# A change to a kernel

A Trainium2 kernel in raw Bass. Each change is traced through the code before it is run; then its result is given, and at the end why.

## The inputs

From the reference program:

~~~python
kernel_name = 'mk_prb_d2_jaxref_r8_c8ced8'
~~~

The reference program's inputs, by name, type and shape:

~~~text
L0_attn_x: float32 [2, 512, 256]
L0_attn_Wq: float32 [256, 128]
L0_attn_Wk: float32 [256, 128]
L0_attn_Wkg1: float32 [256, 16]
L0_attn_Wkg2: float32 [16, 128]
L0_attn_bkg2: float32 [128]
L0_attn_Wv: float32 [256, 256]
L0_attn_Wg: float32 [256, 256]
L0_attn_bg: float32 [256]
L0_attn_Wo: float32 [256, 256]
L0_attn_ln1_w: float32 [256]
L0_attn_ln2_w: float32 [256]
L0_attn_W1: float32 [256, 704]
L0_attn_W3: float32 [256, 704]
L0_attn_W2: float32 [704, 256]
L0_ffn_w_gate_up: float32 [2048, 256]
L0_ffn_w_proj: float32 [256, 1024]
L1_attn_w_qkv: float32 [256, 768]
L1_attn_b_qkv: float32 [768]
L1_attn_w_out: float32 [256, 256]
L1_attn_b_out: float32 [256]
L1_ffn_Wq: float32 [256, 256]
L1_ffn_Wk: float32 [256, 256]
L1_ffn_Wv: float32 [256, 256]
L1_ffn_Wo: float32 [256, 256]
L1_ffn_w_ln1: float32 [256]
L1_ffn_w_ln2: float32 [256]
L1_ffn_Wr: float32 [8, 256]
L1_ffn_Wg: float32 [8, 512, 256]
L1_ffn_Wu: float32 [8, 512, 256]
L1_ffn_Wd: float32 [8, 256, 512]
~~~

## The kernel

This version passes the check below. Parts that the changes do not touch are left out, as marked.

~~~python
import math
import numpy as np
import concourse.bass as bass
from concourse import mybir
from concourse.alu_op_type import AluOpType as ALU
F32 = mybir.dt.float32
F32R = mybir.dt.float32r
BF16 = mybir.dt.bfloat16
I32 = mybir.dt.int32
U32 = mybir.dt.uint32
ACT = mybir.ActivationFunctionType
AX = mybir.AxisListType
P = 128
D = 256
KC = D // P
CH = 512
NC = 2
TPC = CH // P
NT = NC * TPC
# ... lines 20 to 24 left out
SWO = [sum(SW[:i]) for i in range(6)]
SWH = sum(SW)
NE = 8
EI = 512
# ... lines 29 to 48 left out
BLOCKS = 2 * NC * CH // P + NE - 1
ROW = D + 2
EW = 3072
NWB = 4
NXG = 4
ROUTE = [("tri", P), ("ones", P), ("carry", NE * NT), ("blocks", BLOCKS), ("ln2", D)]
CONST = [("ident", P), ("sel", 8 * P), ("selt", 15 * H), ("rope", TPC * 8), ("iota", 8), ("one", 2), ("mask", P)]
class Tally:
    def __init__(self, sem, order):
        self.sem, self.order, self.n = sem, order, 0
    def tick(self, key):
        self.n += 1
        known = self.order.setdefault(key, self.n)
        assert known == self.n, (key, known, self.n)
        return self.sem, 1
    def upto(self, key):
        return self.sem, self.order.get(key, 1)
def build(nc, orders, w_pack, t_pack, c_pack, r_pack, e_pack, vec_pack, bias_pack, x_in, out):
    from contextlib import ExitStack
    ctx = ExitStack()
    with ctx:
        tallies = {}
        def tally(name):
            tallies[name] = Tally(ctx.enter_context(nc.semaphore(name)), orders.setdefault(name, {}))
            return tallies[name]
        def sem(name):
            return ctx.enter_context(nc.semaphore(name))
# ... lines 76 to 96 left out
        X = sb("X", [NT, D], F32)
        rows = sb("rows", [NT, ROW], F32)
        XN = rows[:, :, 0:D]
        XA = sb("XA", [NT, D], F32)
        XTh = sb("XTh", [KC, NC * CH], F32R)
        XTl = sb("XTl", [KC, NC * CH], F32R)
        x1_at = cursor[0]
        X1h = sb("X1h", [KC, NC * CH], F32R)
        X1l = sb("X1l", [KC, NC * CH], F32R)
        NSTG = 3
        stg = sb("stg", [NSTG, STG], F32)
        mlp_at = cursor[0]
# ... lines 109 to 116 left out
        i8 = sb("i8", [TPC, 8], U32)
        region = cursor[0]
        def plan(items, start):
            o, made = start, {}
            for name, shape, dt in items:
                made[name] = at(name, shape, dt, o)
                o += size(shape, dt)
                assert o <= limit, (name, o, limit)
            return made, o
        r0, o = plan([("VTh", [2, NC * CH], F32R), ("VTl", [2, NC * CH], F32R), ("U", [3, CH], F32),
                      ("S", [2, CH], F32), ("QS", [2, CH], F32)], region)
        ffw_at = o
        m0, o = plan([("wgu", [KC, 2048], F32R), ("wpr", [8, D], F32R)], o)
        m1, _ = plan([("w1h", [2, SWH], F32R), ("w1l", [2, SWH], F32R), ("w3h", [2, SWH], F32R),
                      ("w3l", [2, SWH], F32R)], ffw_at)
        qka_at = o
        m2, o = plan([("QT", [NC * CH], F32), ("KT", [NC * CH], F32), ("AT", [NC * CH], F32)], o)
        m3, _ = plan([("w2h", [6, D], F32R), ("w2l", [6, D], F32R)], qka_at)
# ... lines 135 to 139 left out
        m4, o = plan(names0 + [("sel", [8, P], F32R), ("selt", [15 * H], F32), ("KGh", [CH], F32R), ("KGl", [CH], F32R),
                      ("sq", [1, CH], F32), ("acc", [2, CH], F32)], o)
        m5, o1 = plan([("OT", [2, CH], F32), ("otok", [TPC, D], F32), ("cen", [TPC, D], F32)], proj_w_at)
        assert o1 <= o_w_at
        m6, o2 = plan([("wf", [2, CH], F32), ("wb", [CH], BF16), ("ab", [2, CH], BF16), ("sgn", [2, CH], BF16),
                       ("ms", [2, CH], BF16), ("wq", [2, CH], BF16)], o)
        L0 = {**r0, **m0, **m1, **m2, **m3, **m4, **m5, **m6}
        slot_at = [region + 32768, region]
        stacks = []
        for s in range(2):
            q, o = plan([(f"Qs{s}", [H, CH], BF16), (f"Ks{s}", [H, CH], BF16)], slot_at[s])
            stacks.append((q[f"Qs{s}"], q[f"Ks{s}"]))
        qkv_w, _ = plan([("qkv0h", [2 * 768], F32R), ("qkv0l", [2 * 768], F32R), ("qkv1h", [2 * 768], F32R),
                         ("qkv1l", [2 * 768], F32R)], slot_at[1])
# ... lines 154 to 160 stand in the diff
                        ("owner_i", [BLOCKS], I32), ("slot", [2, NT], F32), ("slot_i", [2, NT], U32)], o)
        l1a, _ = plan([("P3", [2, 3, 4, CH], BF16)], o)
# ... lines 163 to 170 stand in the diff
        moe.update(m)
        m, _ = plan([("wb3", [EW], F32)], region + 65536)
        moe.update(m)
        m, _ = plan([("wh", [2, 2, KC, EI], F32R), ("wl", [2, 2, KC, EI], F32R)], slot_at[1])
        moe.update(m)
        m, o = plan([("bsg", [2, EI], F32), ("bhm", [2, EI], F32), ("hT", [2, EI], F32), ("xh", [2, KC, P], F32R),
# ... lines 177 to 184 stand in the diff
            Wh[n], Wl[n] = L0[n + "h"], L0[n + "l"]
        for n in ("w1", "w3", "w2"):
            Wh[n], Wl[n] = L0[n + "h"], L0[n + "l"]
# ... lines 188 to 192 left out
            a = t[:]
            return a if len(a.shape) == 2 else a.rearrange("p a b -> p (a b)")
        def wv(t, n):
# ... lines 196 to 201 stand in the diff
        s_stg = [sem(f"stage{i}_loaded") for i in range(NSTG)]
        s_wf = [sem("ternary0_loaded"), sem("ternary1_loaded")]
# ... lines 204 to 216 stand in the diff
        mm = tally("products_done")
        w_split = tally("weights_split")
        xn_ready = tally("normed_ready")
# ... lines 220 to 222 left out
        dproj = tally("projection_taken")
# ... lines 224 to 263 left out
        blank_set = tally("blank_row_set")
# ... lines 265 to 269 left out
        bxh = tally("block_rows_high")
        bxl = tally("block_rows_low")
        bgate = tally("block_gate")
# ... lines 273 to 278 stand in the diff
            first[u] = len(steps)
            n = FF_STEPS if u[0] == "ff" else 6
            steps += [(u, m, n) for m in range(n)]
        def steps_of(u):
            return [s for s in range(len(steps)) if steps[s][0] == u]
        FF = [s for c in range(NC) for s in steps_of(("ff", c))]
        SWS = [s for c in range(NC) for s in steps_of(("sw", c))]
# ... lines 286 to 293 left out
        N_GLA = NC * H
        ff_slot = {4 + int(1.5 * s): s for s in FF}
        later = {11: [("ot", 0, 0)], 19: [("ot", 0, 1)], 35: [("ot", 1, 1)]}
# ... lines 297 to 310 left out
        ORDER = [("norm", 0, 0), ("norm", 0, 1), ("tr", 0), ("norm", 1, 0), ("norm", 1, 1), ("cast",), ("proj", 0), ("tr", 1),
                 ("z", 0)] + early(0) + [("e1", 0), ("proj", 1), ("sp", 0)] + early(1)
# ... lines 313 to 315 left out
        later[0] = [("sp", 1)]
        for c in range(NC):
# ... lines 318 to 320 left out
        for i in range(N_GLA + 4):
# ... lines 322 to 340 left out
            if i - 1 in ff_slot and ff_slot[i - 1] == FF[-1]:
                ORDER += [("out", s) for s in FF[-LAG:]] + [("ss", NC - 1)]
# ... lines 343 to 350 left out
        TAIL = [[("otok", 1, 0)], [("otok", 1, 1)], [("gn", 1, 0)], [("gn", 1, 1)], [("gn", 1, 2)], [("got", 1, 0)], [("got", 1, 1)],
                [("wo", 1, 0)], [("wo", 1, 1)], [("rms", 1, 0)], [("xat", 1, 0)], [("xat", 1, 1)],
                [("ln", 0, 1)], [("l1", 0, "x1", 0), ("l1", 0, "x1", 1)]]
# ... lines 354 to 368 left out
        ORDER += [("hm", SWS[-1])] + [("l1", 0, "xt", 0), ("l1", 0, "xt", 1)] + [("out", s) for s in SWS[-LAG:]]
        NORM_1 = [("ln", 1, 0), ("ln", 1, 1), ("l1", 1, "x1", 0), ("l1", 1, "x1", 1), ("l1", 1, "xt", 0), ("l1", 1, "xt", 1)]
# ... lines 371 to 373 left out
        N_TILES = 2 * NT
# ... lines 375 to 388 left out
        after = {}
        for n in range(4):
            a, c = branch(n)
            at0 = H * n + 21
            chain = [("at", n, 0), ("at", n, 1), ("wout", n, 0), ("wout", n, 1)]
# ... lines 394 to 428 left out
        for i in range(BLOCKS):
            if i + 1 < BLOCKS:
                ORDER += [("bx", i + 1), ("bw", i + 1, 0)]
            ORDER.append(("gu", i))
            if i + 1 < BLOCKS:
                ORDER.append(("bw", i + 1, 1))
            if i >= 1:
# ... lines 436 to 441 stand in the diff
            return 6 + i if last else 7
        def part3(u, part):
            return L1["P3"][:, u // TPC % 2, part, :, u % TPC * P:(u % TPC + 1) * P]
# ... lines 445 to 450 left out
        tri, ones_m = L1["route"][:, 0:P], L1["route"][:, P:2 * P]
        carry = L1["route"][:, 2 * P:2 * P + NE * NT]
        block_no = L1["route"][:, 2 * P + NE * NT:2 * P + NE * NT + BLOCKS]
        ln2_row = L1["route"][:, 2 * P + NE * NT + BLOCKS:2 * P + NE * NT + BLOCKS + D]
        def raw_half(i, half):
            return wb[i % NWB][:, half * KC * EI:(half + 1) * KC * EI].rearrange("p (k n) -> p k n", k=KC)
# ... lines 457 to 463 left out
        def _(sp):
            sp.dma_start(X[:, 0:TPC, :], x_in[0].rearrange("(t p) d -> p t d", p=P)).then_inc(s_x[0], 16)
# ... lines 466 to 473 left out
            sp.dma_start(X[:, TPC:NT, :], x_in[1].rearrange("(t p) d -> p t d", p=P)).then_inc(s_x[1], 16)
# ... lines 475 to 486 left out
                sp.dma_start(L0["wf"][:, i % 2, :], t_pack[:, p * CH:(p + 1) * CH]).then_inc(s_wf[i % 2], 16)
            for j in range(n0, LAST_JOB["qkv0"] + 1):
                load(j)
# ... lines 490 to 497 stand in the diff
                    sp.dma_start(pieces[PN[at_], pc].rearrange("(b r) t -> r b t", r=P), L1["P3"][:, at_ % 2, pc])\
                        .then_inc(s_pw[PN[at_]], 16)
# ... lines 500 to 511 left out
            for it in ORDER:
                if it[0] == "stk":
                    _, n, half, j, g = it
# ... lines 515 to 527 left out
            def block_weights(i):
                if i >= NWB:
                    sp.wait_ge(*by.upto(i - NWB))
                elif i == 0:
                    sp.wait_ge(*placed.upto("owner"))
                    sp.wait_ge(*mm.upto(("st", 3 * H - 1, 2)))
                elif i == 2:
                    sp.wait_ge(*w_split.upto(len(JOBS) - 1))
                elif i == 3:
                    sp.wait_ge(*pv.upto(QUADS - 1))
                e0 = sp.value_load(L1["owner_i"][0:1, i:i + 1], min_val=0, max_val=(NE - 1) * P)
# ... lines 539 to 568 stand in the diff
            def claim(b, who, key):
                if b in held:
                    pe.wait_ge(*held[b][0].upto(held[b][1]))
                held[b] = (who, key)
            def transposes(b, rows, n=TPC):
                for t in range(n):
                    last = nc.tensor.transpose(banks[b][:, t * P:(t + 1) * P], rows(t), ident[:])
# ... lines 576 to 608 left out
            def project(c):
                for k in range(KC):
                    pe.wait_ge(*lo.upto(("x1", 0, c, k)))
                for b, (w, n, col, who, key) in enumerate([
                        ("kg1", P, 0, lo, ("kg", 0, c)), ("q", P, 0, proj, ("q", c)), ("k", P, 0, dproj, ("k", c)),
# ... lines 614 to 618 left out
                for pr in range(2):
                    claim(5 + pr, dproj, ("g", c, pr))
# ... lines 621 to 625 left out
                claim(7, dproj, ("z", c))
# ... lines 627 to 637 left out
            def mlp_in(s, gb, ub):
                (kind, c), m, n = steps[s]
                for b, gate, who in ((gb, True, sgr), (ub, False, hmr)):
# ... lines 641 to 643 left out
                    if kind == "ff":
# ... lines 645 to 651 left out
            def mlp_out(s, yb):
                u, m, n = steps[s]
                kind, c = u
# ... lines 655 to 659 left out
                M = SW[m] if kind == "sw" else P
                if kind == "ff":
# ... lines 662 to 673 left out
            def square_sums(c):
                pe.wait_ge(*accr2.upto(FF_STEPS * (c + 1) - 1))
                claim(4, dproj, ("ss", c))
# ... lines 677 to 680 left out
            def to_tokens(c, pr):
                pe.wait_ge(*ot_copied.upto((c, 1)))
                b = spare(c, pr)
                claim(b, dproj, ("otok", c, pr))
# ... lines 685 to 713 left out
            def qk_project(u):
# ... lines 715 to 720 left out
                claim(u % 2, dproj if a == 0 else qk_act, ("qkt", u))
# ... lines 722 to 799 left out
            def block_transposes(i):
                pe.wait_ge(s_xg[i % NXG], 16 * (i // NXG + 1))
                claim(6, bxl, i)
                for k in range(KC):
                    last = nc.tensor.transpose(banks[6][:, k * P:(k + 1) * P], moe["xg"][:, i % NXG, k * P:(k + 1) * P], ident[:])
# ... lines 805 to 817 left out
            def block_turn(i):
                pe.wait_ge(*bhid.upto(i))
                claim(4, bht, i)
                transposes(4, lambda t: moe["bhm"][:, i % 2, t * P:(t + 1) * P]).then_inc(*mm.tick(("ht", i)))
# ... lines 822 to 828 left out
            for it in ORDER:
# ... lines 830 to 860 left out
                elif op == "wo":
                    _, c, pr = it
# ... lines 863 to 870 left out
                elif op == "l1":
                    _, c, v, k = it
# ... lines 873 to 891 left out
                elif op == "at":
                    _, n, k = it
# ... lines 894 to 896 left out
                elif op == "wout":
                    _, n, pr = it
# ... lines 899 to 906 left out
                    last.then_inc(*mm.tick(("wout", n, pr)))
                elif op == "mt":
                    _, c, k = it
# ... lines 910 to 929 left out
                    nc.tensor.matmul(banks[7][:, 0:NE * NT], ones_m, L1["before"][:], start=False, stop=True,
                                     skip_group_check=True)
# ... lines 932 to 943 left out
        def _(act):
            def link(ins):
                ins.then_inc(*act_chain.tick(act_chain.n))
                act.wait_ge(*act_chain.upto(act_chain.n - 1))
# ... lines 948 to 1032 left out
            for it in ORDER:
# ... lines 1034 to 1043 left out
                elif op == "z":
                    act.wait_ge(*dproj.upto(("z", it[1])))
                    link(nc.scalar.activation(hm[:, 1, :], hm[:, 0, :], ACT.Abs))
                    nc.scalar.activation(hm[:, 1, :], hm[:, 1, :], ACT.Exp, scale=-1.0).then_inc(*decay.tick(("e", it[1])))
                elif op == "e1":
                    act.wait_ge(*dproj.upto(("e1", it[1])))
                    nc.scalar.activation(hm[:, 1, :], hm[:, 1, :], ACT.Ln).then_inc(*decay.tick(("ln", it[1])))
                elif op == "sp":
                    c = it[1]
                    act.wait_ge(*dproj.upto(("sp", c)))
                    nc.scalar.activation(L0["AT"][:, c * CH:(c + 1) * CH], hm[:, 1, :], ACT.Exp, scale=-1.0 / 16)\
                        .then_inc(*decay.tick(("a", c)))
                elif op == "silug":
                    _, c, pr = it
                    act.wait_ge(*dproj.upto(("g", c, pr)))
# ... lines 1059 to 1068 left out
                elif op == "ot":
                    _, c, half = it
# ... lines 1071 to 1077 left out
                elif op in ("got", "xat"):
                    _, c, k = it
                    high(X1h[:, k, c * CH:(c + 1) * CH], spare(c, k), (op, 0, c, k),
                         scale=None if op == "got" else vec[:, 2 + k:3 + k])
                elif op == "l1":
                    _, c, v, k = it
# ... lines 1084 to 1108 left out
                elif op == "at":
                    _, n, k = it
                    c = branch(n)[1]
                    high(XTh[:, k, c * CH:(c + 1) * CH], side(n == 3, k), ("at", n, k))
                elif op == "mt":
                    _, c, k = it
# ... lines 1115 to 1118 left out
                elif op == "rt" and it[2] == 0:
                    act.wait_ge(*dproj.upto(("gap", it[1])))
                    nc.scalar.activation(small[:, 11, 0:TPC], small[:, 10, 0:TPC], ACT.Exp).then_inc(*gate_e.tick(it[1]))
                elif op == "bx":
# ... lines 1123 to 1128 left out
                    nc.scalar.copy(moe["xh"][:, i % 2], banks[6][:, 0:D].rearrange("p (k n) -> p k n", k=KC)).then_inc(*bxh.tick(i))
                elif op == "bw":
                    _, i, half = it
                    if half == 0:
                        act.wait_ge(s_wb[i % NWB], 16 * (i // NWB + 1))
# ... lines 1134 to 1137 left out
                    nc.scalar.copy(moe["wh"][:, i % 2, half], raw_half(i, half)).then_inc(*wsh.tick((i, half)))
                elif op == "gu":
# ... lines 1140 to 1143 left out
                    nc.scalar.activation(moe["bsg"][:, i % 2, :], banks[i % 2][:], ACT.Silu).then_inc(*bgate.tick(i))
                elif op == "ht":
# ... lines 1146 to 1149 left out
                    nc.scalar.copy(moe["hT"][:, i % 2, :], banks[4][:]).then_inc(*bht.tick(i))
        @block.vector
        def _(dve):
# ... lines 1153 to 1156 left out
            def link(ins):
                tell(ins)
                told()
# ... lines 1160 to 1185 left out
            def norm_rows(layer, c):
                r1, r2 = small[:, 1, 0:TPC], small[:, 1, TPC:2 * TPC]
                rows = [("xt", XN, r1), ("x1", XA, r2)]
# ... lines 1189 to 1197 left out
            def low(dst, b, hi_t, key, scale=None):
                dve.wait_ge(*hi.upto(key))
                if scale is None:
                    ins = nc.vector.tensor_tensor(dst, banks[b][:], hi_t.bitcast(F32), ALU.subtract)
                else:
                    ins = nc.vector.scalar_tensor_tensor(dst, banks[b][:], scale, hi_t.bitcast(F32), ALU.mult, ALU.subtract)
                ins.then_inc(*lo.tick(key))
            def project(c):
# ... lines 1206 to 1208 left out
                nc.vector.tensor_scalar(L0["KT"][:, cs], banks[2][:], HD ** -0.5, None, ALU.mult).then_inc(*dproj.tick(("k", c)))
                low(L0["VTl"][:, 0, cs], 3, L0["VTh"][:, 0, cs], ("v", 0, c, 0))
                low(L0["VTl"][:, 1, cs], 4, L0["VTh"][:, 1, cs], ("v", 0, c, 1))
            def gate_rows(c, pr):
                dve.wait_ge(*mm.upto(("g", c, pr)))
                t0 = c * TPC + 2 * pr
                nc.vector.tensor_tensor(XA[:, t0:t0 + 2, :], banks[5 + pr][:].rearrange("p (t d) -> p t d", t=2),
                                        bias[:, 0:D].unsqueeze(1).broadcast_to([P, 2, D]), ALU.add)\
                    .then_inc(*dproj.tick(("g", c, pr)))
# ... lines 1218 to 1238 left out
            def mlp(s, ub):
# ... lines 1240 to 1243 left out
                if s == 0:
                    dve.wait_ge(*decay.upto(("a", NC - 1)))
# ... lines 1246 to 1250 left out
            def sum_squares(s):
# ... lines 1252 to 1258 left out
                else:
                    dve.wait_ge(*(accr if pool_sums(s - 1) else accr2).upto(s - 1))
                    ins = nc.vector.tensor_tensor(L0["acc"][:, c, :], L0["acc"][:, c, :], L0["sq"][:, 0, :], ALU.add)
                ins.then_inc(*accr2.tick(s))
            squares_summed = set()
            def ff_out(c):
# ... lines 1265 to 1267 left out
                nc.vector.tensor_scalar(v, banks[4][:, 0:TPC], 1.0 / 1024, EPS_F32, ALU.mult, ALU.add).then_inc(*dproj.tick(("ss", c)))
                dve.wait_ge(*dproj.upto(("ss", c)))
                rsqrt(r, v, TPC, 4)
                for t in range(TPC):
                    g = c * TPC + t
                    nc.vector.scalar_tensor_tensor(X[:, g, :], banks[6 + t // 2][:, t % 2 * D:(t % 2 + 1) * D], r[:, t:t + 1],
                                                   X[:, g, :], ALU.mult, ALU.add).then_inc(*ydone.tick((u, t)))
            def gla_update(i):
                c = i // H
                dve.wait_ge(*mm.upto(("rep", i)))
                if i % H == 0:
                    dve.wait_ge(*decay.upto(("a", c)))
                    dve.wait_ge(*dproj.upto(("k", c)))
# ... lines 1281 to 1289 left out
                nc.vector.tensor_tensor_scan(L0["S"][:, i % 2, :], L0["AT"][:, c * CH:(c + 1) * CH], L0["U"][:, i % 3, :], 0.0,
                                             ALU.mult, ALU.add).then_inc(*sc.tick(i))
            def rows_in(c, pr):
                dve.wait_ge(*mm.upto(("otok", c, pr)))
                nc.vector.tensor_copy(L0["otok"][:, 2 * pr:2 * pr + 2, :].rearrange("p t d -> p (t d)"),
                                      banks[spare(c, pr)][:]).then_inc(*dproj.tick(("otok", c, pr)))
            def group_norm(c, stage):
# ... lines 1297 to 1300 left out
                if stage == 0:
                    for pr in range(2):
                        dve.wait_ge(*dproj.upto(("otok", c, pr)))
# ... lines 1304 to 1338 left out
            def ln2_rows(c):
                r = small[:, 1, 0:TPC]
                dve.wait_ge(s_route, 16)
                for t in range(TPC):
                    g = c * TPC + t
                    ins = nc.vector.scalar_tensor_tensor(XN[:, g, :], XA[:, g, :], r[:, t:t + 1], ln2_row,
# ... lines 1345 to 1353 left out
            def sw_out(c):
                u = ("sw", c)
                for pr in range(2):
                    dve.wait_ge(*y.upto(steps_of(u)[-1]))
                    t0 = c * TPC + 2 * pr
# ... lines 1359 to 1371 left out
            def v_rows(u):
                pr = u // 2
                a, _, t1 = tile(u)
                t0 = t1 - 1
# ... lines 1376 to 1378 left out
                if a == 0:
                    for i in range(2):
                        ins = nc.vector.tensor_tensor(dst[:, i], src[:, i],
# ... lines 1382 to 1387 left out
            def qk_rows(u):
# ... lines 1389 to 1392 left out
                nc.vector.tensor_tensor(q, banks[u % 2][:], bias[:, D:D + 512], ALU.add).then_inc(*dproj.tick(("qkt", u)))
# ... lines 1394 to 1431 left out
            def out_rows(n, pr):
                a, c = branch(n)
                dve.wait_ge(*mm.upto(("wout", n, pr)))
                if a == 0:
                    dve.wait_ge(*x_sum.upto(c))
                t0 = c * TPC + 2 * pr
                src = banks[side(n == 3, pr)][:].rearrange("p (t d) -> p t d", t=2)
                dst, add = ((X, X), (XA, XN))[a]
                nc.vector.tensor_tensor(dst[:, t0:t0 + 2, :], src, add[:, t0:t0 + 2, :], ALU.add)\
                    .then_inc(*dproj.tick(("wout", n, pr)))
            def router_top(c):
                dve.wait_ge(*mm.upto(("lgt", c)))
                nc.vector.tensor_copy(L1["lgs"][:], banks[7][:].rearrange("p (t n) -> p t n", n=P)[:, :, 0:8])\
                    .then_inc(*dproj.tick(("lgt", c)))
                dve.wait_ge(*dproj.upto(("lgt", c)))
# ... lines 1447 to 1449 left out
            def router_index(c):
# ... lines 1451 to 1453 left out
                nc.vector.tensor_tensor(small[:, 10, 0:TPC], m8[:, :, 1], m8[:, :, 0], ALU.subtract).then_inc(*dproj.tick(("gap", c)))
                link(nc.vector.tensor_copy(L1["choice"][:, c * TPC:(c + 1) * TPC, :], i8[:, :, 0:2]))
# ... lines 1456 to 1468 left out
            def count_before():
# ... lines 1470 to 1474 left out
                nc.vector.tensor_tensor(before, upto_, both, ALU.subtract).then_inc(*mixed.tick("before"))
                nc.vector.tensor_copy(rows[:, :, D], L1["share"][:, 0, :]).then_inc(*share_set.tick(0))
            def place_rows():
# ... lines 1478 to 1488 left out
                link(nc.vector.scalar_tensor_tensor(pos, start.unsqueeze(2).broadcast_to([P, NE, NT]), float(P),
                                                    rank.rearrange("p (e t) -> p e t", t=NT), ALU.mult, ALU.add))
                tell(nc.vector.tensor_tensor(L1["place"][:, 0], L1["hot"][:, 0], pos, ALU.mult))
                link(nc.vector.tensor_tensor(pos, L1["hot"][:, 1], pos, ALU.mult))
                for j in range(2):
                    tell(nc.vector.tensor_reduce(L1["slot"][:, j, :], L1["place"][:, j].rearrange("p e t -> p t e"), AX.X, ALU.add))
                tell(nc.vector.tensor_reduce(L1["owner"][:], L1["within"][:], AX.X, ALU.add))
# ... lines 1496 to 1499 left out
            for it in ORDER:
                op = it[0]
                if op == "norm":
                    _, c, stage = it
# ... lines 1504 to 1521 left out
                elif op == "z":
# ... lines 1523 to 1526 left out
                    nc.vector.tensor_scalar(hm[:, 0, :], banks[7][:], vec[:, 8:9], None, ALU.add).then_inc(*dproj.tick(("z", c)))
                    dve.wait_ge(*dproj.upto(("z", c)))
                    nc.vector.tensor_scalar(hm[:, 2, :], hm[:, 0, :], -1.0, 0.0, ALU.mult, ALU.max)\
                        .then_inc(*dproj.tick(("neg", c)))
                    gate_rows(c, 0)
                    gate_rows(c, 1)
                elif op == "e1":
                    dve.wait_ge(*decay.upto(("e", it[1])))
                    nc.vector.tensor_scalar(hm[:, 1, :], hm[:, 1, :], 1.0, None, ALU.add).then_inc(*dproj.tick(("e1", it[1])))
                elif op == "sp":
                    dve.wait_ge(*dproj.upto(("neg", it[1])))
                    dve.wait_ge(*decay.upto(("ln", it[1])))
                    nc.vector.tensor_tensor(hm[:, 1, :], hm[:, 1, :], hm[:, 2, :], ALU.add).then_inc(*dproj.tick(("sp", it[1])))
# ... lines 1540 to 1557 left out
                elif op in ("got", "xat"):
                    _, c, k = it
                    cs = slice(c * CH, (c + 1) * CH)
                    low(X1l[:, k, cs], spare(c, k), X1h[:, k, cs], (op, 0, c, k),
                        scale=None if op == "got" else vec[:, 2 + k:3 + k])
                elif op == "wo":
                    _, c, pr = it
                    dve.wait_ge(*mm.upto(("wo", c, pr)))
                    t0 = c * TPC + 2 * pr
                    nc.vector.tensor_tensor(XA[:, t0:t0 + 2, :], banks[spare(c, pr)][:].rearrange("p (t d) -> p t d", t=2),
                                            XN[:, t0:t0 + 2, :], ALU.add).then_inc(*dproj.tick(("wo", c, pr)))
                elif op == "rms":
                    for pr in range(2):
                        dve.wait_ge(*dproj.upto(("wo", it[1], pr)))
# ... lines 1572 to 1576 left out
                elif op == "l1":
                    _, c, v, k = it
# ... lines 1579 to 1596 left out
                elif op == "at":
                    _, n, k = it
# ... lines 1599 to 1601 left out
                elif op == "wout":
                    out_rows(it[1], it[2])
                elif op == "xm":
                    c = it[1]
                    if it[2] == 0:
                        for pr in range(2):
                            dve.wait_ge(*dproj.upto(("wout", c, pr)))
# ... lines 1609 to 1613 left out
                elif op == "mt":
                    _, c, k = it
# ... lines 1616 to 1623 left out
                elif op == "put" and it[1] == 1:
                    dve.wait_ge(s_put[0], 16 * NT)
                    nc.vector.tensor_copy(rows[:, :, D], L1["share"][:, 1, :]).then_inc(*share_set.tick(1))
                elif op == "bx":
# ... lines 1628 to 1631 left out
                    nc.vector.tensor_tensor(moe["xl"][:, i % 2], banks[6][:, 0:D].rearrange("p (k n) -> p k n", k=KC),
                                            moe["xh"][:, i % 2].bitcast(F32), ALU.subtract).then_inc(*bxl.tick(i))
                elif op == "bw":
                    _, i, half = it
                    dve.wait_ge(*wsh.upto((i, half)))
                    if half == 0:
                        dve.wait_ge(s_wb[i % NWB], 16 * (i // NWB + 1))
                    nc.vector.tensor_tensor(moe["wl"][:, i % 2, half], raw_half(i, half), moe["wh"][:, i % 2, half].bitcast(F32),
                                            ALU.subtract).then_inc(*wsl.tick((i, half)))
                elif op == "gu":
# ... lines 1642 to 1645 left out
                        dve.wait_ge(*mm.upto(("ht", i - 2)))
                    nc.vector.tensor_tensor(moe["bhm"][:, i % 2, :], moe["bsg"][:, i % 2, :], banks[2 + i % 2][:], ALU.mult)\
                        .then_inc(*bhid.tick(i))
# ... lines 1649 to 1658 stand in the diff
                name, c, m, _src = JOBS[j]
                pool.wait_ge(s_stg[j % NSTG], 16 * (j // NSTG + 1))
                h_, l_ = flat(Wh[name])[:, c:c + m], flat(Wl[name])[:, c:c + m]
# ... lines 1662 to 1686 left out
            def mlp(s):
                (kind, c), m, n = steps[s]
                M = SW[m] if kind == "sw" else P
# ... lines 1690 to 1692 left out
                if kind == "ff" and pool_sums(s):
# ... lines 1694 to 1696 left out
                    else:
                        pool.wait_ge(*accr.upto(s - 1))
                        ins = nc.gpsimd.tensor_tensor(L0["acc"][:, c, :], L0["acc"][:, c, :], L0["sq"][:, 0, :], ALU.add)
# ... lines 1700 to 1709 left out
            def rotate(u):
                pool.wait_ge(*dproj.upto(("qkt", u)))
                qv = L1["qkt"][:, u % 3, :].rearrange("p (h d) -> p h d", d=HD)
                wide = lambda lo_, n_: rope[:, u % TPC, lo_:lo_ + n_].unsqueeze(1).broadcast_to([P, 2 * H, n_])
# ... lines 1714 to 1721 left out
            for it in ORDER:
# ... lines 1723 to 1744 left out
                elif op == "xb":
                    c = it[1]
                    pool.wait_ge(*xn_ready.upto((1, c, "xt")))
                    v = X[:, c * TPC:(c + 1) * TPC, :]
                    nc.gpsimd.tensor_tensor(v, v, bias[:, 1024:1280].unsqueeze(1).broadcast_to([P, TPC, D]), ALU.add)\
                        .then_inc(*xbias.tick(c))
                elif op == "ones":
                    if it[1] == 0:
                        pool.wait_ge(*y.upto(SWS[-1]))
# ... lines 1754 to 1761 stand in the diff
                    else:
                        pool.wait_ge(*mm.upto(("v", N_TILES // 2 - 1)))
                        pool.wait_ge(*xbias.upto(1))
# ... lines 1765 to 1776 left out
                elif op == "xm" and it[2] == 0:
                    c = it[1]
                    for pr in range(2):
                        pool.wait_ge(*dproj.upto(("wout", c, pr)))
                    v = X[:, c * TPC:(c + 1) * TPC, :]
                    nc.gpsimd.tensor_tensor(v, v, XA[:, c * TPC:(c + 1) * TPC, :], ALU.add).then_inc(*x_sum.tick(c))
                elif op == "put":
# ... lines 1784 to 1790 stand in the diff
                            bounds_check=BLOCKS * P - 1, oob_is_err=True).then_inc(s_put[j], 16)
# ... lines 1792 to 1806 stand in the diff
        K, N = w.shape
        kc = (K + P - 1) // P
        o = np.zeros((kc * P, n or N), w.dtype)
        o[:K, :N] = w
        return o.reshape(kc, P, -1).transpose(1, 0, 2).reshape(P, -1)
    by_value = lambda w: w.reshape(w.shape[0], H, HD).transpose(0, 2, 1).reshape(w.shape[0], D)
    seg = {"kg1": rows(f["L0_attn_Wkg1"], P), "q": rows(f["L0_attn_Wq"]), "k": rows(f["L0_attn_Wk"]),
           "v": rows(by_value(f["L0_attn_Wv"])), "g": rows(by_value(f["L0_attn_Wg"])), "kg2": rows(f["L0_attn_Wkg2"]),
           "o": rows(f["L0_attn_Wo"].reshape(H, HD, D).transpose(1, 0, 2).reshape(D, D)),
           "w1": rows(f["L0_attn_W1"]), "w3": rows(f["L0_attn_W3"])}
# ... lines 1817 to 1819 left out
    seg["w2"] = w2.transpose(1, 0, 2).reshape(P, -1)
    qkv = f["L1_attn_w_qkv"].reshape(D, H, 3, HD).transpose(0, 2, 1, 3).reshape(D, 768)
    seg["qkv0"] = rows(qkv)
    seg["qkv1"] = rows(np.concatenate([f["L1_ffn_Wq"].T, f["L1_ffn_Wk"].T, f["L1_ffn_Wv"].T], 1))
    seg["wo0"], seg["wo1"] = rows(f["L1_attn_w_out"]), rows(f["L1_ffn_Wo"].T)
    seg["wr"] = rows(f["L1_ffn_Wr"].T, P)
    for name, n in SEGMENTS:
        assert seg[name].shape == (P, n), (name, seg[name].shape)
    w_pack = np.concatenate([seg[n] for n, _ in SEGMENTS], 1)
    gu = f["L0_ffn_w_gate_up"].reshape(16, P, D).transpose(1, 0, 2).reshape(P, -1)
    pr = f["L0_ffn_w_proj"].reshape(2, P, 1024).transpose(1, 0, 2).reshape(P, -1)
    t_pack = np.concatenate([gu, pr], 1)
    vec = np.zeros((P, 16), np.float32)
    for i, n in enumerate(("L0_attn_ln1_w", "L0_attn_ln2_w", "L1_ffn_w_ln1", "L1_ffn_w_ln2")):
        vec[:, 2 * i:2 * i + 2] = f[n].reshape(2, P).T
    vec[:, 8] = f["L0_attn_bkg2"]
    e_pack = np.concatenate([np.concatenate([rows(f["L1_ffn_Wg"][e].T), rows(f["L1_ffn_Wu"][e].T), rows(f["L1_ffn_Wd"][e].T)], 1)
                             for e in range(NE)], 0)
    b = np.concatenate([f["L0_attn_bg"].reshape(H, HD).T.reshape(-1),
                        f["L1_attn_b_qkv"].reshape(H, 3, HD).transpose(1, 0, 2).reshape(-1), f["L1_attn_b_out"]])
    return w_pack, t_pack, e_pack, vec, np.ascontiguousarray(np.broadcast_to(b, (P, 1280)))
def constants(ln2):
# ... lines 1842 to 1851 left out
    iota = np.broadcast_to(np.arange(8, dtype=np.float32), (P, 8))
    parts = {"ident": ident, "sel": sel.reshape(P, -1), "selt": selt, "rope": rope.reshape(P, -1), "iota": iota,
             "one": np.ones((P, 2), np.float32), "mask": np.where(r[None, :] > r[:, None], NEG, 0.0)}
    c_pack = np.concatenate([parts[n] for n, _ in CONST], 1).astype(np.float32)
    route = {"tri": r[:, None] < r[None, :], "ones": np.ones((P, P)),
             "carry": np.broadcast_to(np.arange(NE * NT) % NT > 0, (P, NE * NT)),
             "blocks": np.broadcast_to(np.arange(BLOCKS), (P, BLOCKS)), "ln2": np.broadcast_to(ln2, (P, D))}
    r_pack = np.concatenate([route[n] for n, _ in ROUTE], 1).astype(np.float32)
    return c_pack, r_pack
def kernel(**inputs):
# ... lines 1862 to 1866 left out
              "bias_pack": bias, "x_in": np.asarray(inputs["L0_attn_x"])}
    arrays = {k: np.ascontiguousarray(v) for k, v in arrays.items()}
    def program(orders):
# ... lines 1870 to 1880 stand in the diff
~~~

## The check

Each version is built for the chip and then run in the instruction-level simulator with its race detector on. The run must end, and the outputs must be finite and agree with the reference within bounds. A version can fail by a data race, a semaphore race, a deadlock, NaN or inf, wrong values, a read of memory that it has not written, or a refusal by the build. The simulator fills memory that was never written with NaN and refuses most reads of bytes that still belong to an earlier tile.

## Change 1, to the kernel above

~~~diff
--- before.py
+++ after.py
@@ -154,7 +154,7 @@
         l1, o = plan([("Va0", [NT, H, 17], F32), ("Va1", [NT, H, 17], F32)], region + 65536)
         l1b, o1 = plan([("PTb", [4, 1280], F32), ("lgT", [CH], F32), ("lgs", [TPC, 8], F32),
                         ("Osb", [CH], F32), ("mtok", [TPC, 12], BF16), ("mT", [2, CH], BF16),
-                        ("route", [sum(n for _, n in ROUTE)], F32), ("blank", [ROW], F32), ("choice", [NT, 2], F32),
+                        ("route", [sum(n for _, n in ROUTE)], F32), ("blank", [D], F32), ("choice", [NT, 2], F32),
                         ("share", [2, NT], F32), ("hot", [2, NE, NT], F32), ("both", [NE * NT], F32),
                         ("upto", [NE * NT], F32), ("before", [NE * NT], F32), ("place", [2, NE, NT], F32),
                         ("counts", [4, NE], F32), ("within", [BLOCKS, NE], F32), ("owner", [BLOCKS], F32),
@@ -163,8 +163,9 @@
         l1c, o2 = plan([("qkt", [3, CH], F32), ("rr", [2, CH], F32), ("rt", [2, 32, 4], F32)], mlp_at)
         wo_w, _ = plan([("wo0h", [512], F32R), ("wo0l", [512], F32R), ("wo1h", [512], F32R), ("wo1l", [512], F32R),
                         ("wrh", [256], F32R), ("wrl", [256], F32R)], x1_at)
-        pta, _ = plan([("PTa", [4, 1280], F32)], mlp_at)
-        moe, o = plan([("wb0", [EW], F32), ("wb1", [EW], F32), ("xg", [NXG, ROW], F32), ("ys", [2, D], F32)], slot_at[0])
+        pta, o = plan([("PTa", [4, 1280], F32)], mlp_at)
+        l1d, _ = plan([("spare", [BLOCKS, 2], F32)], o)
+        moe, o = plan([("wb0", [EW], F32), ("wb1", [EW], F32), ("xg", [NXG, ROW], F32)], slot_at[0])
         assert o <= slot_at[0] + 32768
         m, o = plan([("wb2", [EW], F32)], x1_at + 10240)
         assert o <= mlp_at
@@ -177,8 +178,10 @@
                      ("xl", [2, KC, P], F32R)], mlp_at)
         assert o <= mlp_at + 20480
         moe.update(m)
+        m, _ = plan([("yt", [2, NT, D], F32), ("ys", [NXG, D], F32)], region + 82944)
+        moe.update(m)
         wb = [moe[f"wb{i}"] for i in range(NWB)]
-        L1 = {**l1, **l1a, **l1b, **l1c, **pta}
+        L1 = {**l1, **l1a, **l1b, **l1c, **l1d, **pta}
         CONSTS = 16 * (len(CONST) + 2)
         Wh, Wl = {}, {}
         for n in ("kg1", "q", "k", "v", "g", "kg2", "o"):
@@ -196,6 +199,7 @@
             return flat(t).rearrange("p (k n) -> p k n", n=n)
         banks = [ctx.enter_context(nc.psum_tensor(f"bank{i}", [P, CH], F32)) for i in range(8)]
         pieces = nc.dram_tensor("pieces", [4, 3, 512, CH], BF16).ap()
+        results = nc.dram_tensor("results", [(2 * NT + BLOCKS) * P, D], F32).ap()
         sorted_rows = nc.dram_tensor("sorted_rows", [BLOCKS * P, ROW], F32).ap()
         s_const = sem("constants_loaded")
         s_x = [sem("x0_loaded"), sem("x1_loaded")]
@@ -204,13 +208,14 @@
         s_pw = [sem(f"pieces{n}_written") for n in range(4)]
         s_mrow = [sem("maxima_rows0_placed"), sem("maxima_rows1_placed")]
         s_stack = [[sem(f"stack{i}_half{j}_loaded") for j in range(2)] for i in range(2)]
-        s_out = sem("residual_written")
+        s_out = sem("output_written")
         s_route = sem("routing_constants_loaded")
         s_blank = sem("blank_rows_written")
         s_put = [sem("first_choice_rows_put"), sem("second_choice_rows_put")]
         s_wb = [sem(f"block_weights{i}_loaded") for i in range(NWB)]
         s_xg = [sem(f"block_rows{i}_loaded") for i in range(NXG)]
-        s_add = sem("block_added_to_output")
+        s_res = [sem(f"block_result{i}_put") for i in range(NXG)]
+        s_yt = [sem(f"results{i}_loaded") for i in range(NT // 2)]
         dve_chain = tally("dve_chain")
         act_chain = tally("act_chain")
         pool_chain = tally("pool_chain")
@@ -273,6 +278,7 @@
         bhid = tally("block_hidden")
         bht = tally("block_hidden_turned")
         by = tally("block_result")
+        summed = tally("output_summed")
         units = [("ff", c) for c in range(NC)] + [("sw", c) for c in range(NC)]
         steps, first = [], {}
         for u in units:
@@ -436,6 +442,7 @@
                 ORDER.append(("dn", i - 1))
             ORDER.append(("ht", i))
         ORDER.append(("dn", BLOCKS - 1))
+        ORDER += [("sum", h) for h in range(NT // 2)]
         def spare(c, i):
             return 3 if c == 0 else i
         def side(last, i):
@@ -490,8 +497,9 @@
             sp.wait_ge(*y.upto(SWS[-1]))
             sp.dma_start(L1["route"][:], r_pack).then_inc(s_route, 16)
             sp.wait_ge(*blank_set.upto("rows"))
-            sp.dma_start(sorted_rows.rearrange("(b p) d -> p b d", p=P),
-                         L1["blank"][:].unsqueeze(1).broadcast_to([P, BLOCKS, ROW])).then_inc(s_blank, 16)
+            by_block = sorted_rows.rearrange("(b p) d -> p b d", p=P)
+            sp.dma_start(by_block[:, :, 0:D], L1["blank"][:].unsqueeze(1).broadcast_to([P, BLOCKS, D])).then_inc(s_blank, 16)
+            sp.dma_start(by_block[:, :, D:ROW], L1["spare"][:]).then_inc(s_blank, 16)
             def write_pieces(at_):
                 sp.wait_ge(*p_l.upto(4 * at_ + 3))
                 for pc in range(3):
@@ -539,30 +547,32 @@
                 sp.dma_start(wb[i % NWB][:], e_pack[bass.ds(e0, P), :]).then_inc(s_wb[i % NWB], 16)
             def block_rows(i):
                 if i >= NXG:
-                    sp.wait_ge(s_add, 16 * (i - NXG + 1))
+                    sp.wait_ge(s_res[i % NXG], 16 * (i // NXG))
                 elif i == 0:
                     for j in range(2):
                         sp.wait_ge(s_put[j], 16 * NT)
                 sp.dma_start(moe["xg"][:, i % NXG, :], sorted_rows[i * P:(i + 1) * P, :]).then_inc(s_xg[i % NXG], 16)
-            def residual(c):
-                for pr in range(2):
-                    sp.wait_ge(*dproj.upto(("wout", 2 + c, pr)))
-                sp.dma_start(out[c * CH:(c + 1) * CH, :].rearrange("(t p) d -> p t d", p=P),
-                             X[:, c * TPC:(c + 1) * TPC, :]).then_inc(s_out, 16)
-            for i in range(2):
+            for i in range(NWB - 1):
                 block_weights(i)
                 block_rows(i)
-            block_weights(2)
-            block_rows(2)
-            block_rows(3)
-            residual(0)
-            block_weights(3)
-            residual(1)
-            for i in range(NXG, BLOCKS):
+            block_rows(NXG - 1)
+            block_weights(NWB - 1)
+            for i in range(NWB, BLOCKS):
+                block_weights(i)
                 block_rows(i)
-                block_weights(i)
-            sp.wait_ge(s_out, 2 * 16)
-            sp.wait_ge(s_add, BLOCKS * 16)
+            for i in range(NXG):
+                sp.wait_ge(s_res[i], 16 * ((BLOCKS - 1 - i) // NXG + 1))
+            for h in range(NT // 2):
+                for j in range(2):
+                    r0 = (j * NT + 2 * h) * P
+                    sp.dma_start(moe["yt"][:, j, 2 * h:2 * h + 2, :], results[r0:r0 + 2 * P, :].rearrange("(t p) d -> p t d", p=P))\
+                        .then_inc(s_yt[h], 16)
+            for h in range(NT // 2):
+                sp.wait_ge(*summed.upto(h))
+                c, t0 = h // 2, h % 2 * 2 * P
+                sp.dma_start(out[c, t0:t0 + 2 * P, :].rearrange("(t p) d -> p t d", p=P), X[:, 2 * h:2 * h + 2, :])\
+                    .then_inc(s_out, 16)
+            sp.wait_ge(s_out, 16 * (NT // 2))
         @block.tensor
         def _(pe):
             held = {}
@@ -1649,10 +1659,18 @@
                 elif op == "dn":
                     i = it[1]
                     dve.wait_ge(*mm.upto(("dn", i)))
-                    if i >= 2:
-                        dve.wait_ge(s_add, 16 * (i - 1))
-                    nc.vector.tensor_scalar(moe["ys"][:, i % 2, :], banks[5 + 2 * (i % 2)][:, 0:D],
+                    if i >= NXG:
+                        dve.wait_ge(s_res[i % NXG], 16 * (i // NXG))
+                    nc.vector.tensor_scalar(moe["ys"][:, i % NXG, :], banks[5 + 2 * (i % 2)][:, 0:D],
                                             moe["xg"][:, i % NXG, D:D + 1], None, ALU.mult).then_inc(*by.tick(i))
+                elif op == "sum":
+                    h = it[1]
+                    x = X[:, 2 * h:2 * h + 2, :]
+                    for pr in range(2):
+                        dve.wait_ge(*dproj.upto(("wout", 2 + h // 2, pr)))
+                    dve.wait_ge(s_yt[h], 32)
+                    link(nc.vector.tensor_tensor(x, x, moe["yt"][:, 0, 2 * h:2 * h + 2, :], ALU.add))
+                    nc.vector.tensor_tensor(x, x, moe["yt"][:, 1, 2 * h:2 * h + 2, :], ALU.add).then_inc(*summed.tick(h))
         @block.gpsimd
         def _(pool):
             def split_job(j):
@@ -1754,8 +1772,10 @@
                         for a in range(2):
                             nc.gpsimd.memset(L1[f"Va{a}"][:, :, :, HD:HD + 1], 1.0).then_inc(*ones_set.tick("v" if a else "v0"))
                         pool.wait_ge(*ones_set.upto("v"))
-                        nc.gpsimd.memset(L1["blank"][:, 0:D + 1], 0.0).then_inc(*blank_set.tick("zero"))
-                        nc.gpsimd.iota(L1["blank"][:, D + 1:D + 2].bitcast(I32), [[0, 1]], base=NT * P, channel_multiplier=1)\
+                        nc.gpsimd.memset(L1["blank"][:], 0.0).then_inc(*blank_set.tick("zero"))
+                        nc.gpsimd.memset(L1["spare"][:], 0.0).then_inc(*blank_set.tick("shares"))
+                        pool.wait_ge(*blank_set.upto("shares"))
+                        nc.gpsimd.iota(L1["spare"][:, :, 1].bitcast(I32), [[P, BLOCKS]], base=2 * NT * P, channel_multiplier=1)\
                             .then_inc(*blank_set.tick("rows"))
                         nc.gpsimd.iota(rows[:, :, D + 1].bitcast(I32), [[P, NT]], base=0, channel_multiplier=1)\
                             .then_inc(*blank_set.tick("tokens"))
@@ -1784,7 +1804,12 @@
                     j = it[1]
                     pool.wait_ge(*placed.upto("rank"))
                     pool.wait_ge(*share_set.upto(j))
-                    pool.wait_ge(s_blank, 16)
+                    pool.wait_ge(s_blank, 32)
+                    if j == 1:
+                        pool.wait_ge(s_put[0], 16 * NT)
+                        nc.gpsimd.iota(rows[:, :, D + 1].bitcast(I32), [[P, NT]], base=NT * P, channel_multiplier=1)\
+                            .then_inc(*blank_set.tick("second"))
+                        pool.wait_ge(*blank_set.upto("second"))
                     for g in range(NT):
                         nc.gpsimd.indirect_dma_start(
                             sorted_rows, bass.IndirectOffsetOnAxis(ap=L1["slot_i"][:, j, g:g + 1], axis=0), rows[:, g, :], None,
@@ -1792,15 +1817,10 @@
                 elif op == "dn":
                     i = it[1]
                     pool.wait_ge(*by.upto(i))
-                    if i == 0:
-                        pool.wait_ge(s_out, 2 * 16)
-                    else:
-                        pool.wait_ge(s_add, 16 * i)
                     pool.wait_ge(s_xg[i % NXG], 16 * (i // NXG + 1))
                     nc.gpsimd.indirect_dma_start(
-                        out, bass.IndirectOffsetOnAxis(ap=moe["xg"][:, i % NXG, D + 1:D + 2].bitcast(U32), axis=0),
-                        moe["ys"][:, i % 2, :], None, bounds_check=(NT + 1) * P - 1, oob_is_err=True,
-                        compute_op=ALU.add).then_inc(s_add, 16)
+                        results, bass.IndirectOffsetOnAxis(ap=moe["xg"][:, i % NXG, D + 1:D + 2].bitcast(U32), axis=0),
+                        moe["ys"][:, i % NXG, :], None, bounds_check=(2 * NT + BLOCKS) * P - 1, oob_is_err=True).then_inc(s_res[i % NXG], 16)
 def pack_inputs(inp):
     f = {k: np.asarray(v) for k, v in inp.items()}
     def rows(w, n=None):
@@ -1870,11 +1890,11 @@
         nc = _bacc.Bacc("TRN2", target_bir_lowering=False, num_devices=1)
         args = {k: nc.dram_tensor(k, list(v.shape), mybir.dt.from_np(v.dtype), kind="ExternalInput").ap()
                 for k, v in arrays.items()}
-        o = nc.dram_tensor("out", [(NT + 1) * P, D], F32, kind="ExternalOutput").ap()
+        o = nc.dram_tensor("out", [NC, CH, D], F32, kind="ExternalOutput").ap()
         build(nc, orders, out=o, **args)
         return nc
     orders = {}
     program(orders)
     nc = program(orders)
     r = _run(nc, [arrays], core_ids=[0])
-    return r.results[0]["out"][:NT * P].reshape(NC, CH, D)
+    return r.results[0]["out"]
~~~

### Trace

1. The hunks in order.
- `blank` shrinks from ROW to D floats.
- `spare` [BLOCKS, 2] is placed after `PTa`, and `ys` leaves `slot_at[0]`.
- `yt` [2, NT, D] and `ys` [NXG, D] go to region+82944.
- DRAM `results` is added. `s_add` becomes `s_res[4]`, `s_yt[4]` appears, and so does the tally `summed`.
- ORDER gains four `("sum", h)` entries.
- SP's blank write becomes two DMAs. `block_rows` waits on `s_res`, `residual` goes, and result loads and output stores are added.
- DVE `dn` uses four `ys` slots, and `sum` is new.
- Pool fills `blank` and `spare`, waits for `s_blank` 32, and rewrites the destination column before put 1. Its `dn` scatters plainly into `results`.
- `out` becomes [NC, CH, D].

2. Space at region+82944. `Va0` and `Va1` are 8*H*17*4 bytes each. With H = 16 that is 8704 each, so `l1` ends at 65536+17408 = 82944. `PTb` starts there and takes 4*1280*4 = 20480 bytes. `yt` is 2*8*256*4 = 16384 and `ys` is 4*256*4 = 4096, together 20480. The pair covers exactly `PTb`, and `lgT`, `route`, `slot_i` and `owner_i` lie beyond. `wb3` ends at 65536+12288 = 77824, below it.

3. Is `PTb` or the overlaid `P3` still in use at the first `ys` write? DVE waits `mm.upto(("dn", 0))`. PE issues that matmul after the attention products, and the Trainium skill's TensorE page says matmuls complete in program order. The writers of `PTb` precede those products, and `P3` was drained to `pieces` before the stacks were loaded. The first `yt` load waits for `s_res`, hence for `by`, hence for the same `mm`. No live byte is hit.

4. `spare` is 23*2*4 = 184 bytes, since BLOCKS = 16+8-1 = 23. It sits at mlp_at+20480. `l1c` ends at mlp_at+11264. The moe tiles there take 3*4096+2*2048 = 16384, bounded by the assert at +20480. What follows at +20480 is allocated in lines 109 to 116, which are left out. If the MLP tiles reach past 20480, the bytes are dead after `pool.wait_ge(*y.upto(SWS[-1]))`, which precedes the memset. If another tile starts there, it would be damaged. The printed lines do not decide this, and it remains the least certain place.

5. Fill of `blank` and `spare`. The ticks are zero = 1, shares = 2, rows = 3. Pool waits for shares (2) before the iota over `spare[:, :, 1]`, so the memset of the same bytes is ordered. SP waits for rows (3), which implies all three instructions. The iota shape [P, 23] fits `[[P, BLOCKS]]`. Values run from 2048 to 2048+22*128+127 = 4991. `results` has (16+23)*128 = 4992 rows and the bound is 4991, so the last value fits.

6. Are all bytes of `sorted_rows` written? Columns 0:D come from `blank` and D:ROW from `spare`, row b*128+p in both. Shape [128, 23, 2] matches on both sides with a contiguous last dim. Each DMA adds 16 and Pool waits for 32, the total, so no partial count can pass. Column D is zero and D+1 is a private destination.

7. The destination column. The first iota gives g*128+p, 0 to 1023. For put 1, Pool waits `s_put[0]` at 128, the sum of eight DMAs. The readers of the column are then finished before the iota with base 1024 overwrites it. `pool.wait_ge(*blank_set.upto("second"))` then orders the iota before the DMAs. DVE's share copy touches column D only and is waited through `share_set`. Put 0 is issued earlier on the same queue, so the new wait can be met.

8. `s_res` through the blocks. At i = 0..3 DVE does not wait. Pool waits `by(i)` and `s_xg`, then scatters with +16 on slot i. At i = 4 DVE waits `s_res[0]` >= 16, so block 0 has left `ys` slot 0. At i = 13 it waits `s_res[1]` >= 48, from blocks 1, 5 and 9. At i = 22 it waits `s_res[2]` >= 80, from 2, 6, 10, 14 and 18. Only one DMA per slot semaphore is in flight, because DMA i needs `by(i)`, which needed the earlier one. The DMA page's warning about shared semaphores is met.

9. `block_rows(i)` waits the same value. Does that release `xg` slot i%4? The scatter of i-4 read its offsets there and has landed. It followed `by(i-4)`, which covers DVE's share read, and the transposes came before that. This closes it.

10. SP order. Weights and rows 0, 1, 2, rows 3, weights 3, then for 4..22 weights first and rows second. `block_weights(4)` waits `by(0)`, which needs block 0 and, by ORDER, `bx` 1 and 2, `gu` 1 and weights 1 and 2, all loaded. At i = 22 it waits `by(18)`; the engines need at most block 19 or 20 before `dn` 18, and those are loaded. `block_rows(22)` waits for scatter 18, which Pool can issue. No cycle forms.

11. The removed waits on `s_out` and `s_add` in Pool ordered accumulating DMAs on `out`. Now each destination is named once: tokens 0..1023, 1024..2047, and private pads. Plain scatters to disjoint rows need no mutual order. Eight unordered scatters into `sorted_rows` have the same form. Both tensors in the call have width 256.

12. Final waits on `s_res`: (22-i)//4+1 gives 6, 6, 6, 5, in all 23. All of `results` rows 0..2047 are written by then, since each token is put once per choice.

13. Result loads. For h = 0 the rows are 0:256 and 1024:1280; for h = 3, 768:1024 and 1792:2048. Each shape is [128, 2, 256], with two DMAs per `s_yt[h]`, and DVE waits for 32. `link` completes the first add before the second reads `x`.

14. Does X hold the residual? `out_rows` writes X for a = 0, and `sum` waits `("wout", 2 + h // 2, pr)`, the same keys `residual` used. Nothing printed writes X afterwards. Both operands are SBUF fp32 from partition 0, legal for VectorE.

15. Output. SP waits `summed.upto(h)`. c = h//2 and t0 is 0 or 256. The four stores fill [2, 512, 256], and `s_out` reaches 64, which is waited for. The new op `sum` passes through the other engines' `elif` chains, whose tails are partly left out; the printed branches do not match it.

16. Weighing. No fault was found in semaphores, bounds or coverage. The riskiest new access is the reuse of `ys` and `xg` slots by asynchronous scatters, closed by `dve.wait_ge(s_res[i % NXG], 16 * (i // NXG))` and its twin in `block_rows`. What is left is the unseen neighbour of `spare`. The forecast is that the version passes.

Verdict before the run: it passes the check (chance of passing: 85 in 100).

### Result

The version passed the check. It also gave the right result on a Trainium2 chip.

## Why change 1 passed

A near version failed with a data race:

~~~text
RaceCondition: Single-core race (core 0)
WRITE(results) without proper synchronization with prior op WRITE(results) that updates block_result3_put to 80, but this WRITE only waited on block_result3_put >= 64. Both are SDMA packets (numbered per (queue, engine) ring, over the whole run, in the order their producers registered them): prior is packet #35 on SWDGE queue 0 (qPoolDynamic) engine 8; current is packet #36 on SWDGE queue 0 (qPoolDynamic) engine 8: same ring (engine 8), but no packet from #35 up to (not including) #36 carries DMB or WB, and a bit on the later packet itself orders nothing before it. Remedy: DMB or WB on the ear [cut]
[cut]
~~~

From that version to this one (the hunks that bear on the fault; 4 others are left out):

~~~diff
--- before.py
+++ after.py
@@ -199,5 +200,5 @@
         banks = [ctx.enter_context(nc.psum_tensor(f"bank{i}", [P, CH], F32)) for i in range(8)]
         pieces = nc.dram_tensor("pieces", [4, 3, 512, CH], BF16).ap()
-        results = nc.dram_tensor("results", [(2 * NT + 1) * P, D], F32).ap()
+        results = nc.dram_tensor("results", [(2 * NT + BLOCKS) * P, D], F32).ap()
         sorted_rows = nc.dram_tensor("sorted_rows", [BLOCKS * P, ROW], F32).ap()
         s_const = sem("constants_loaded")
@@ -497,6 +498,7 @@
             sp.dma_start(L1["route"][:], r_pack).then_inc(s_route, 16)
             sp.wait_ge(*blank_set.upto("rows"))
-            sp.dma_start(sorted_rows.rearrange("(b p) d -> p b d", p=P),
-                         L1["blank"][:].unsqueeze(1).broadcast_to([P, BLOCKS, ROW])).then_inc(s_blank, 16)
+            by_block = sorted_rows.rearrange("(b p) d -> p b d", p=P)
+            sp.dma_start(by_block[:, :, 0:D], L1["blank"][:].unsqueeze(1).broadcast_to([P, BLOCKS, D])).then_inc(s_blank, 16)
+            sp.dma_start(by_block[:, :, D:ROW], L1["spare"][:]).then_inc(s_blank, 16)
             def write_pieces(at_):
                 sp.wait_ge(*p_l.upto(4 * at_ + 3))
@@ -1771,6 +1773,8 @@
                             nc.gpsimd.memset(L1[f"Va{a}"][:, :, :, HD:HD + 1], 1.0).then_inc(*ones_set.tick("v" if a else "v0"))
                         pool.wait_ge(*ones_set.upto("v"))
-                        nc.gpsimd.memset(L1["blank"][:, 0:D + 1], 0.0).then_inc(*blank_set.tick("zero"))
-                        nc.gpsimd.iota(L1["blank"][:, D + 1:D + 2].bitcast(I32), [[0, 1]], base=2 * NT * P, channel_multiplier=1)\
+                        nc.gpsimd.memset(L1["blank"][:], 0.0).then_inc(*blank_set.tick("zero"))
+                        nc.gpsimd.memset(L1["spare"][:], 0.0).then_inc(*blank_set.tick("shares"))
+                        pool.wait_ge(*blank_set.upto("shares"))
+                        nc.gpsimd.iota(L1["spare"][:, :, 1].bitcast(I32), [[P, BLOCKS]], base=2 * NT * P, channel_multiplier=1)\
                             .then_inc(*blank_set.tick("rows"))
                         nc.gpsimd.iota(rows[:, :, D + 1].bitcast(I32), [[P, NT]], base=0, channel_multiplier=1)\
@@ -1817,5 +1821,5 @@
                     nc.gpsimd.indirect_dma_start(
                         results, bass.IndirectOffsetOnAxis(ap=moe["xg"][:, i % NXG, D + 1:D + 2].bitcast(U32), axis=0),
-                        moe["ys"][:, i % NXG, :], None, bounds_check=(2 * NT + 1) * P - 1, oob_is_err=True).then_inc(s_res[i % NXG], 16)
+                        moe["ys"][:, i % NXG, :], None, bounds_check=(2 * NT + BLOCKS) * P - 1, oob_is_err=True).then_inc(s_res[i % NXG], 16)
 def pack_inputs(inp):
     f = {k: np.asarray(v) for k, v in inp.items()}
~~~

The easiest place to break is the set of `results` rows that the padding slots of different blocks name. With `s_add` gone, Pool's scatters are plain and nothing orders block i against the block just before it; the wait on its own `s_res` slot is for the block four back.

In the near version every padding row carried `base=2 * NT * P` plus the partition, so a padding slot at partition p named row 2048+p in every block. The message reports that overlap: a write to `results` that takes `block_result3_put` to 80 (the slot's fifth, block 19) and a later one that had only waited for 64 (block 15). The later one is likely a block from 20 to 22.

Here `[[P, BLOCKS]]` over `L1["spare"][:, :, 1]` gives block b row 2048+128b+p, and `by_block[:, :, D:ROW]` writes it into that block's rows. The last is 4991, inside 4992 rows. Real tokens take 0 to 1023 for the first choice and 1024 to 2047 for the second.

The deciding rule is the DMA page's: two DMAs through the same engine that write the same bytes are not ordered by it, and the ordering the page gives for them is the completion semaphore. The message agrees. In the kernel before, `pool.wait_ge(s_add, 16 * i)` serialised the scatters, which all padding aimed at one spare block.

The trace in hindsight. The forecast was right. Steps 5, 6 and 11 decided it: private padding rows 2048 to 4991, written per block, so plain scatters share no destination. Step 8 covers the slot reuse. Step 4 left the neighbour of `spare` at mlp_at+20480 open on left-out lines; the pass shows no harm from it in this run. Step 3 rested on left-out lines for the `PTb` writers and for the draining of `P3` before the stacks load, step 15 partly on left-out `elif` tails; the pass contradicts neither.

To carry over. When a chain of waits between indirect scatters is removed, list the destination rows of every DMA that may be in flight together, padding rows included, and check that no row is named by two of them.
